# A change to a kernel

A Trainium2 kernel in raw Bass. Each change is traced through the code before it is run; then its result is given, and at the end why.

## The inputs

The reference program's inputs, by name, type and shape:

~~~text
x: float32 [6250, 128]
src: int32 [100000]
dst: int32 [100000]
edge_attr_16: float32 [100000, 16]
L0_gnn_Wq: float32 [128, 128]
L0_gnn_Wk: float32 [128, 128]
L0_gnn_Wv: float32 [128, 128]
L0_gnn_W0: float32 [128, 128]
L0_gnn_ln1_g: float32 [128]
L0_gnn_ln1_b: float32 [128]
L0_gnn_fc1_w: float32 [128, 512]
L0_gnn_fc1_b: float32 [512]
L0_gnn_fc2_w: float32 [512, 128]
L0_gnn_fc2_b: float32 [128]
L0_gnn_ln2_g: float32 [128]
L0_gnn_ln2_b: float32 [128]
L1_gnn_req_emb: float32 [1, 16]
L1_gnn_W1f: float32 [160, 128]
L1_gnn_b1f: float32 [128]
L1_gnn_W2f: float32 [128, 128]
L1_gnn_b2f: float32 [128]
L1_gnn_W1b: float32 [160, 128]
L1_gnn_b1b: float32 [128]
L1_gnn_W2b: float32 [128, 128]
L1_gnn_b2b: float32 [128]
L1_gnn_Wu: float32 [128, 128]
L1_gnn_bu: float32 [128]
L1_gnn_eps: float32 [1]
~~~

## The kernel

This version passes the check below. Parts that the changes do not touch are left out, as marked.

~~~python
from contextlib import ExitStack
import concourse.bass as bass
from concourse import mybir
F32 = mybir.dt.float32
BF16 = mybir.dt.bfloat16
I32 = mybir.dt.int32
ALU = mybir.AluOpType
ACT = mybir.ActivationFunctionType
AX_X = mybir.AxisListType.X
ds = bass.ds
P = 128
N = 6250
D = 128
E = 100000
H = 8
DH = D // H
FF = 512
FC = FF // P
EA = 16
HALF = E // 2
EPS = 1e-5
BIG = 1e30
NT = 125
TILES = N // NT
GRP = 5
GROUPS = TILES // GRP
# ... lines 27 to 30 left out
W = P
G = 14
CH = G * P
NW = N + W
PIECES = ((0, 4), (4, 3), (7, 4), (11, 3))
NP_ = len(PIECES)
PVA = 7
HW = H * G
RING = 4
# ... lines 40 to 44 left out
ITERS0 = -(-(NB0 + N // W - RING) // RING)
assert RING * ITERS0 + RING + 4 <= TE <= P
BLK = -(-HALF // CH)
NB = 2 * BLK
assert NB == NB0
BASE1 = BLK * CH
END1 = BASE1 + HALF
ALL1 = (NB + 1) * CH
ITERS1 = -(-(NB + N // W - RING) // RING)
assert RING * ITERS1 + RING + 4 <= TE <= P
EG = 7
KE = EG * EA
KR = KE - EA
EN = EG * D
NE = G // EG
MAGIC = 1.5 * 2 ** 23
FAR = 1e5
BASE = 8
EP, EQ = 125, 400
def gnn_kernel(nc, x, src, dst, ea, wq, wk, wv, w0, ln1g, ln1b, fc1w, fc1b, fc2w, fc2b, ln2g, ln2b,
               req, w1f, b1f, w2f, b2f, w1b, b1b, w2b, b2b, wu, bu, eps, out):
    with ExitStack() as ctx:
# ... lines 67 to 72 left out
        kv_tab = dram("kv_tab", (N, 2 * D), F32)
        q_tab = dram("q_tab", (NW, D), F32)
        y_tab = dram("y_tab", (2 * N, D), F32)
        d0 = dram("d0", (ALL0 + DC,), F32)
        i0 = dram("i0", (ALL0,), I32)
        d1 = dram("d1", (ALL1,), F32)
        i1 = dram("i1", (ALL1,), I32)
        ea1 = dram("ea1", (ALL1, EA), F32)
        firsts = [dram(f"first{l}", (NB,), F32) for l in range(2)]
        tabs = [dram(f"tab{l}", (TE, 5), I32) for l in range(2)]
        negs = [dram(f"neg{l}", (TE,), F32) for l in range(2)]
        ways = dram("ways", (TE, 2), F32)
        xs = sb("xs", [P, TILES * D])
# ... lines 86 to 90 left out
        w0_sb = sb("w0_sb", [P, D])
        fc1_sb = sb("fc1_sb", [P, FF])
        fc2_sb = sb("fc2_sb", [P, FC, D])
        fc1b_sb = sb("fc1b_sb", [P, FC])
        rows = sb("rows", [P, 5, D])
        w1x = sb("w1x", [P, 2 * D])
        w1blk = sb("w1blk", [KE + 1, 2 * EN])
        w2u = sb("w2u", [P, 3 * D])
        b2col = sb("b2col", [P, 2])
        bucol = sb("bucol", [P, 1])
        dbu = sb("dbu", [2, D])
        epsc = sb("epsc", [P, 1])
        eps_ln = sb("eps_ln", [P, 1])
        tab_sb = [sb(f"tab_sb{l}", [1, 5 * TE], I32) for l in range(2)]
        iters_sb = sb("iters_sb", [1, 4], I32)
# ... lines 106 to 109 left out
        eat = sb("eat", [P, 2 * G * EA])
        eaT = sb("eaT", [KE + 1, 2 * NE * P])
        mark = sb("mark", [P, 4])
        ARENA = 32864
        arena = sb("arena", [P, ARENA])
        top = [0]
        def carve(n, start=None):
            if start is not None:
                top[0] = start
            a = arena[:, top[0]:top[0] + n]
            top[0] += n
            assert top[0] <= ARENA, top[0]
            return a
# ... lines 123 to 128 left out
        idx = carve(RING * G).bitcast(I32)
# ... lines 130 to 151 left out
        w1r = carve(2 * D)[0:EA]
        reql = carve(KE + 1)[0:EA]
        b1row = carve(2 * D)[0:1]
        reql_one = carve(KE + 1)[0:1]
        w2wu = carve(4 * D)
        assert top[0] <= hot0 + 2 * CH
        xT = carve(2 * GRP * P, 0)
# ... lines 159 to 165 stand in the diff
        assert FW >= ALL0 + DC - 1 - E and FW >= BASE1 - HALF
        fill = carve(FW)
        carve(0, small)
        iota_r = carve(64)
        first = carve(NB + 2)
# ... lines 171 to 176 left out
        nTa = carve(GRP * NT, 0)
# ... lines 178 to 186 left out
        yst = carve(2 * GRP * 2 * D)
# ... lines 188 to 193 left out
        idx1 = carve(2 * G).bitcast(I32)
# ... lines 195 to 205 left out
        s_w = sem("s_w"); s_w2 = sem("s_w2"); s_w3 = sem("s_w3"); s_blk = sem("s_blk"); s_dst = sem("s_dst")
        s_x = [sem(f"s_x{k}") for k in range(GROUPS // 2)]
# ... lines 208 to 210 left out
        s_ca = sem("s_ca"); s_cv = sem("s_cv"); s_kvo = [sem(f"s_kvo{k}") for k in range(3)]
        s_pre = sem("s_pre"); s_d0 = sem("s_d0"); s_arr = sem("s_arr"); s_ea = sem("s_ea"); s_eac = sem("s_eac")
        s_first = [sem(f"s_first{l}") for l in range(2)]
        s_tab = sem("s_tab"); s_tabo = [sem(f"s_tabo{l}") for l in range(2)]
        s_tabi = [sem(f"s_tabi{l}") for l in range(2)]
        s_dv = sem("s_dv"); s_wq = sem("s_wq"); s_init = sem("s_init"); s_bank = sem("s_bank"); s_wu = sem("s_wu")
# ... lines 217 to 221 left out
        l_g = [[sem(f"l_g{u}_{k}") for k in range(NP_)] for u in range(RING)]
        l_hot = sem("l_hot"); l_sq = sem("l_sq"); l_hT = sem("l_hT"); l_q = sem("l_q"); l_prod = sem("l_prod")
        l_dif = sem("l_dif"); l_penl = sem("l_penl"); l_dcr = sem("l_dcr"); l_paq = sem("l_paq"); l_paqc = sem("l_paqc")
# ... lines 225 to 235 left out
        n_y = sem("n_y"); n_ys = sem("n_ys"); n_yo = sem("n_yo"); n_yfree = sem("n_yfree")
# ... lines 237 to 241 left out
        m_dcr = sem("m_dcr"); m_sel = sem("m_sel"); m_hot = sem("m_hot"); m_eTp = sem("m_eTp"); m_eT = sem("m_eT"); m_u = sem("m_u")
        m_hid = sem("m_hid"); m_con = sem("m_con"); m_agg = sem("m_agg"); m_acc = sem("m_acc")
        f_o = sem("f_o"); f_r = sem("f_r"); f_x = sem("f_x"); f_tp = sem("f_tp"); f_var = sem("f_var"); f_sd = sem("f_sd")
        f_out = sem("f_out"); f_dma = sem("f_dma")
        block = ctx.enter_context(nc.Block())
# ... lines 247 to 252 stand in the diff
        def bases(eng, *pairs):
            for s_, lag in pairs:
                eng.sem_inc(s_, BASE - lag)
        def counter(eng, name, start):
            c = eng.alloc_register(name)
            eng.reg_mov(c, start)
            return c
        def passes3(eng, one_pass):
            one_pass(0, None, None)
            one_pass(1, 0, None)
            with eng.Fori(0, GROUPS - 2) as i:
                one_pass(i + 2, i + 1, i)
            one_pass(None, GROUPS - 1, GROUPS - 2)
            one_pass(None, None, GROUPS - 1)
# ... lines 267 to 285 left out
        def _(sp):
            for k, w in enumerate((wq, wk, wv)):
                sp.dma_start(wqkv[:, k * D:(k + 1) * D], w).then_inc(s_w, 16)
            x_rows = x.rearrange("(p t) d -> p t d", t=TILES)
            span = 2 * GRP
            for k in range(GROUPS // 2):
                sp.dma_start(v3(xs[:, :], TILES)[0:NT, k * span:(k + 1) * span, :], x_rows[:, k * span:(k + 1) * span, :]).then_inc(s_x[k], 16)
                if k == 0:
                    sp.dma_start(v3(xs[:, :], TILES)[NT:P, :, :], x_rows[0:P - NT, :, :]).then_inc(s_xr, 16)
            one = lambda a: a.rearrange("(a n) -> a n", a=1)
            sp.wait_ge(s_pool, 3)
            sp.dma_start(one(d0[0:1]), fill[0:1, 0:1]).then_inc(s_d0, 16)
            sp.dma_start(one(d0[E + 1:ALL0 + DC]), fill[1:2, 0:ALL0 + DC - 1 - E]).then_inc(s_d0, 16)
            sp.wait_ge(s_pre, 1)
            sp.dma_start(d0[1:1 + E].rearrange("(h p c) -> p h c", h=2, c=EQ), v3(dstf, 2)[0:EP]).then_inc(s_d0, 16)
            sp.wait_ge(s_d0, 48)
            marks = lambda a: a[0:NB * CH].rearrange("(b c) -> b c", c=CH)[:, 0:1]
            sp.dma_start(firsts[0].rearrange("(b c) -> b c", c=1), marks(d0[1:1 + NB * CH]), allow_slow_non_contiguous=True).then_inc(s_first[0], 16)
            gap, tail = BASE1 - HALF, ALL1 - END1
            sp.dma_start(one(d1[HALF:BASE1]), fill[0:1, 0:gap]).then_inc(s_ea, 16)
            sp.dma_start(one(d1[END1:ALL1]), fill[0:1, 0:tail]).then_inc(s_ea, 16)
            for h, b in ((0, 0), (1, BASE1)):
                sp.dma_start(d1[b:b + HALF].rearrange("(p c) -> p c", c=EQ), v3(dstf, 2)[0:EP, h, :]).then_inc(s_ea, 16)
            sp.wait_ge(s_first[0], 16)
            spread = lambda l: sp.dma_start(first[:, 0:NB], firsts[l].rearrange("(a b) -> a b", a=1).to_broadcast([P, NB])).then_inc(s_first[l], 16)
            spread(0)
            sp.dma_start(one(i0[E:ALL0]), fill[2:3, 0:ALL0 - E].bitcast(I32)).then_inc(s_arr, 16)
            sp.dma_start(i0[0:E].rearrange("(h p c) -> p h c", h=2, c=EQ), v3(srci, 2)[0:EP]).then_inc(s_arr, 16)
            sp.dma_start(q_tab[N:NW, :].rearrange("(p a) f -> p (a f)", p=16), fill[4:20, 0:W * D // 16]).then_inc(s_arr, 16)
            sp.dma_start(one(i1[HALF:BASE1]), fill[2:3, 0:gap].bitcast(I32)).then_inc(s_ea, 16)
            sp.dma_start(one(i1[END1:ALL1]), fill[2:3, 0:tail].bitcast(I32)).then_inc(s_ea, 16)
            sp.dma_start(ea1[HALF:BASE1, :].rearrange("(p a) f -> p (a f)", p=16),
# ... lines 318 to 326 stand in the diff
                sp.dma_start(negs[l].rearrange("(p c) -> p c", c=1), tbe[0:TE, 5:6]).then_inc(s_tabo[l], 16)
                if l:
                    sp.dma_start(ways, tbe[0:TE, 7:9]).then_inc(s_tabo[l], 16)
            def load_table(l):
                sp.wait_ge(s_tabo[l], 32 + 16 * l)
                sp.dma_start(tab_sb[l][:, :], tabs[l].rearrange("(a e) f -> a (e f)", a=1)).then_inc(s_tabi[l], 16)
# ... lines 333 to 374 stand in the diff
                off = entry0(chunk, 0, NB * CH)
                sp.dma_start(v3(idx, RING)[:, r, :], by_lane(i0[ds(off, CH)])).then_inc(l_ix[r], 16)
            def load_heads(chunk, r):
                off = entry0(chunk, 0, NB * CH)
                sp.dma_start(v3(dcol, RING)[:, r, 0:G], by_lane(d0[ds(off, CH)])).then_inc(l_ld[r], 16)
                sp.dma_start(v3(dcol, RING)[:, r, G:DC], by_lane(d0[ds(off + G, CH)])[:, 0:2]).then_inc(l_ld[r], 16)
            def load_line(chunk):
                off = entry0(chunk, 0, NB * CH)
                sp.dma_start(dstb, d0[ds(off, DB)].rearrange("(a n) -> a n", a=1).to_broadcast([P, DB])).then_inc(l_db, 16)
# ... lines 384 to 389 stand in the diff
                u = r % 2
                if b_ is not None:
                    sp.wait_ge(s_d0, 48)
                    sp.wait_ge(l_dcr, picked)
                load_heads(new + 2, (r + 2) % RING)
                sp.wait_ge(s_arr, 16 * 3)
                sp.wait_ge(l_ml, ended)
                load_index(new + 4, r)
                sp.wait_ge(s_d0, 48)
                sp.wait_ge(l_hT, formed)
                load_line(new + 3)
                sp.wait_ge(s_arr, 16 * 3)
                sp.wait_ge(l_q, asked)
                load_queries(new + 3, 1 - u)
                for c in (ended, picked, formed):
                    sp.reg_add(c, c, 1)
                sp.reg_add(asked, asked, NP_)
                if r == RING - 1:
                    sp.reg_add(all_i, all_i, 16)
# ... lines 409 to 429 stand in the diff
            passes4(sp, sp_edges, n0, 4)
            for r in range(RING):
                sp.wait_ge(s_init, 3)
                sp.wait_ge(l_ix[r], all_i)
                sp.wait_ge(l_ld[r], all_d if r < 2 else all_f)
            sp.wait_ge(s_init, 3)
            sp.wait_ge(l_db, all_l)
            sp.wait_ge(l_qw[0], all_d)
            sp.wait_ge(l_qw[1], all_e)
            sp.sem_inc(l_over, 1)
# ... lines 440 to 449 stand in the diff
            sp.wait_ge(m_buf, 4)
            n1 = sp.value_load(iters_sb[0:1, 1:2], min_val=1, max_val=ITERS1)
            spent = counter(sp, "spent", BASE + NP_)
            copied = counter(sp, "copied", BASE + 1)
# ... lines 454 to 456 left out
            sp.sem_inc(f_dma, 32)
            eat_s = v3(eat, 2)
            def offset(chunk):
                return sp.value_load(tab_sb[1][0:1, ds(5 * chunk, 1)], min_val=0, max_val=NB * CH)
            def load_attr(chunk, u):
                off = offset(chunk)
                sp.dma_start(eat_s[:, u, :], ea1[ds(off, CH), :].rearrange("(p g) f -> p (g f)", g=G)).then_inc(m_at[u], 16)
            def load_edges(chunk, u):
                off = offset(chunk)
                sp.dma_start(v3(idx1, 2)[:, u, :], i1[ds(off, CH)].rearrange("(p g) -> p g", g=G)).then_inc(m_ix[u], 16)
                sp.dma_start(v3(dcol1, 2)[:, u, :], d1[ds(off, CH)].rearrange("(p g) -> p g", g=G)).then_inc(m_ld[u], 16)
# ... lines 468 to 472 left out
            def sp_msgs(r, new, a_, b_, c_):
                u = r % 2
                if new is not None:
# ... lines 476 to 480 left out
                    sp.reg_add(spent, spent, NP_)
                    sp.reg_add(prepared, prepared, 1)
                if c_ is not None:
                    base = sp.value_load(tab_sb[1][0:1, ds(5 * c_ + 1, 1)], min_val=0, max_val=N - W)
                    sp.wait_ge(f_out, made)
                    sp.wait_ge(f_dma, stored)
                    sp.dma_start(out[ds(base, W), :], v3(fout, 2)[:, 1 - u, :]).then_inc(f_dma, 16)
                    sp.reg_add(made, made, 1)
                    sp.reg_add(stored, stored, 16)
            load_attr(0, 0)
            load_attr(1, 1)
            load_edges(0, 0)
# ... lines 493 to 499 stand in the diff
            g = nc.gpsimd
            g.memset(ident[:, :], 0.0).then_inc(s_const, 1)
            g.memset(ones[:, :], 1.0).then_inc(s_const, 1)
            pool.wait_ge(s_const, 2)
# ... lines 504 to 511 left out
            pool.wait_ge(s_pool, 2)
            g.memset(fill[0:1, :], -1.0).then_inc(s_pool, 1)
            g.iota(iota_r, [[RING, 64]], base=0, channel_multiplier=0, allow_small_or_imprecise_dtypes=True).then_inc(s_pool, 1)
            g.memset(eat[:, :], 0.0)
            g.memset(eaT[:, :], 1.0)
# ... lines 517 to 522 stand in the diff
                pool.wait_ge(s_kvo[k], 32 * len(range(k, GROUPS, KVR)))
            pool.wait_ge(s_d0, 48)
            pool.wait_ge(s_arr, 16 * 3)
            pool.wait_ge(s_ea, 16 * 10)
            pool.wait_ge(s_tabi[0], 32)
            pool.sem_inc(s_init, 1)
            pool.wait_ge(s_init, 3)
            slot_free = counter(pool, "slot_free", BASE - RING + 1)
            landed = counter(pool, "landed", 16)
            n0 = pool.value_load(iters_sb[0:1, 0:1], min_val=1, max_val=ITERS0)
            kv_s = kv.rearrange("p (u g d) -> p u g d", u=RING, g=G)
            def gather_chunk(r):
                pool.wait_ge(s_init, 3)
                pool.wait_ge(l_ix[r], landed)
                pool.wait_ge(l_pvb, slot_free)
                for k, (s0, n) in enumerate(PIECES):
# ... lines 539 to 544 left out
            with pool.Fori(0, n0):
# ... lines 546 to 551 left out
            def pool_pass(new, mid, old):
                if new is not None:
                    pool.wait_ge(n_h1, new + 1)
                    g.tensor_tensor(v3(h1c[:, ds((new % 2) * (GRP * D), GRP * D)], GRP), v3(h1, GRP),
                                    rows[:, 2:3, :].to_broadcast([P, GRP, D]), ALU.add).then_inc(n_h1c, 1)
                if old is not None:
                    pool.wait_ge(n_xT, old + 1)
# ... lines 559 to 565 stand in the diff
            pool.wait_ge(s_tabi[1], 48)
            n1 = pool.value_load(iters_sb[0:1, 1:2], min_val=1, max_val=ITERS1)
            yg_s = yg.rearrange("p (u g d) -> p u g d", u=RING, g=G)
            def gather_edges(r):
                u = r % 2
# ... lines 571 to 573 left out
                for k, (s0, n) in enumerate(PIECES):
                    for t in range(s0, s0 + n):
                        g.indirect_dma_start(yg_s[:, r, t, :], None, y_tab,
# ... lines 577 to 586 left out
                gather_ring()
            pool.wait_ge(m_buf, 4)
            pool.wait_ge(m_ix[0], landed)
            pool.wait_ge(m_ix[1], landed)
            g.memset(mark[:, 1:2], 0.0)
# ... lines 592 to 626 stand in the diff
                    act_first(i + 1)
                if i >= KVR:
                    act.wait_ge(s_kvo[i % KVR], 32 * (i // KVR))
                for t in range(GRP):
                    j = i * GRP + t
# ... lines 632 to 637 stand in the diff
            a.activation(w1blk[KR:KE + 1, :].rearrange("p (k g d) -> p k g d", k=2, g=EG),
                         bank(1)[KR:KE + 1, 0:2 * D].rearrange("p (k d) -> p k d", k=2)[:, :, None, :].to_broadcast([KE + 1 - KR, 2, EG, D]),
                         ACT.Copy).then_inc(s_wcp, 1)
            act.wait_ge(s_wcp, 2)
            for k, w in enumerate((w1f, w1b)):
                act.dma_start(w1blk[KR:KE, (k + 1) * EN - D:(k + 1) * EN], w[D:D + EA, :]).then_inc(s_w3, 16)
# ... lines 644 to 646 left out
            act.wait_ge(s_init, 3)
            act.wait_ge(s_njc, 1)
            n0 = act.value_load(iters_sb[0:1, 0:1], min_val=1, max_val=ITERS0)
            bases(act, (l_penl, 0), (l_paqc, 0), (l_e, 0), (l_cur, 0), (l_avT, 0), (l_sq, 0))
# ... lines 651 to 655 left out
            asked = counter(act, "act_asked", BASE)
            contrib_s = contrib.rearrange("p (u g h w) -> p u g h w", u=2, g=G, h=H)
            def lane_masks(chunk, u, r):
# ... lines 659 to 662 left out
                a.activation(line, line, ACT.Square, bias=njc[:, ds(chunk, 1)]).then_inc(l_sq, 1)
                act.wait_ge(l_sq, plus2)
                if asked_from(chunk):
                    act.wait_ge(l_q, asked)
                a.activation(ucol[:, ds(chunk, 1)], line[:, CH - 1:CH], ACT.Relu, scale=-1.0, bias=1.0)
                a.activation(hotT.rearrange("n (u g e) -> n u g e", u=2, g=G)[:, u, :, :], line.rearrange("n (e g) -> n g e", g=G),
                             ACT.Relu, scale=-1.0, bias=1.0).then_inc(l_hT, 1)
# ... lines 670 to 672 left out
            def penalties(u, r):
# ... lines 674 to 676 left out
                a.activation(v3(penl, RING)[:, r, 0:HW].rearrange("p (h g) -> p h g", h=H)[:, :, 1:G],
                             steps[:, None, 1:G].to_broadcast([P, H, G - 1]), ACT.Copy, scale=-BIG).then_inc(l_penl, 1)
                act.reg_add(plus1, plus1, 1)
            def act_edges(r, new, a_, b_, c_, e_):
                u = r % 2
                if b_ is not None:
                    a.activation(v3(dcr, 2)[:, u, :], v3(dcol, RING)[:, (r + 2) % RING, 1:G + 1], ACT.Identity,
                                 bias=nj[0][:, ds(b_, 1)]).then_inc(l_dcr, 1)
                if c_ is not None:
                    a.activation(uc[:, 1 - u:2 - u], ucol[:, ds(c_, 1)], ACT.Copy)
                    act.wait_ge(l_agg, minus3)
                    a.activation(v3(cur, 2)[:, 1 - u, :], bank(5)[:, 0:RW], ACT.Copy).then_inc(l_cur, 1)
                if e_ is not None:
                    base = act.value_load(tab_sb[0][0:1, ds(5 * e_ + 1, 1)], min_val=0, max_val=N)
                    act.wait_ge(l_ra, minus4)
                    a.activation(nodes[:, ds(base, W)], bank(7)[:, 0:W], ACT.Copy).then_inc(l_avT, 1)
# ... lines 693 to 701 left out
                act.reg_add(asked, asked, NP_)
# ... lines 703 to 705 left out
            act.reg_mov(asked, BASE + NP_)
            passes4(act, act_edges, n0, 4)
# ... lines 708 to 712 left out
            def relu(new, c):
                act.wait_ge(n_f1, new * FC + (c + 1))
                a.activation(v3(ffT, FC)[:, c, :], bank(4 + 2 * (c % 2), 2)[:, 0:GRP * P], ACT.Relu,
                             bias=fc1b_sb[:, c:c + 1]).then_inc(n_f1s, 1)
# ... lines 717 to 720 left out
            def act_pass(new, mid, old):
# ... lines 722 to 744 left out
                if old is not None:
                    act.wait_ge(n_xTp, old + 2)
                    act.wait_ge(n_x1c, old + 1)
                    a.activation(nTx, bank(0, 2)[:, 0:GRP * P], ACT.Copy).then_inc(n_xT, 1)
                    act.wait_ge(n_y, old + 1)
                    act.wait_ge(n_yfree, old + 1)
# ... lines 751 to 757 stand in the diff
            n1 = act.value_load(iters_sb[0:1, 1:2], min_val=1, max_val=ITERS1)
            bases(act, (m_eT, 0), (m_con, 0), (m_dcr, 0), (m_sel, 0), (f_r, 0), (f_sd, 0))
            prev = counter(act, "act_prev", BASE - 1)
            older = counter(act, "act_older", BASE - 2)
            third = counter(act, "act_third", BASE + 3)
# ... lines 763 to 767 left out
            def act_rows(chunk, u, before):
                act.wait_ge(m_ld[u], landed_)
                act.wait_ge(m_hot, before)
                a.activation(dcr1, v3(dcol1, 2)[:, u, :], ACT.Identity, bias=nj[1][:, ds(chunk, 1)]).then_inc(m_dcr, 1)
                a.activation(v3(sel, 2)[:, u, :], way_sb[:, ds(chunk * 2, 2)], ACT.Copy).then_inc(m_sel, 1)
            def act_attr(u, made_):
                act.wait_ge(m_eTp, made_)
                a.activation(v3(eaT, 2)[0:KE, u, :], bank(4)[0:KE, 0:NE * P], ACT.Copy).then_inc(m_eT, 1)
# ... lines 776 to 780 left out
            def act_msgs(r, new, a_, b_, c_):
# ... lines 782 to 792 left out
                if b_ is not None:
# ... lines 794 to 796 left out
                    a.activation(outT, bank(4)[:, NE * P:NE * P + W], ACT.Relu, bias=bucol[:, :]).then_inc(f_r, 1)
# ... lines 798 to 812 left out
        def _(pe):
# ... lines 814 to 818 left out
            def pe_first(i):
# ... lines 820 to 822 left out
                for t in range(GRP):
                    j = i * GRP + t
                    last = tp(bank(0, 2)[:, t * P:t * P + NT], xs[0:NT, j * D:(j + 1) * D], ident[0:NT, 0:NT])
                last.then_inc(s_xTp, 1)
            pe_first(0)
            for i in range(GROUPS):
                if i + 1 < GROUPS:
                    pe_first(i + 1)
                pe.wait_ge(s_xT, i + 1)
                for t in range(GRP):
                    j = i * GRP + t
                    if j >= 6:
                        pe.wait_ge(*((s_cv, vecs(j - 6)) if j % 2 else (s_ca, acts(j - 6))))
                    mm(bank(2 + j % 6)[0:NT, 0:QKV], v3(xT, 2)[:, i % 2, t * P:t * P + NT], wqkv[:, :]).then_inc(s_kv, 1)
            pe.wait_ge(s_ca, acts(TILES - 1))
            pe.wait_ge(s_cv, vecs(TILES - 1))
            pe.wait_ge(s_w2, 16 * (9 + 6 + 5 + 2 * (EG - 1) + 3))
            pe.wait_ge(s_blk, 5)
            for k in range(2):
                last = tp(bank(0)[:, k * D:(k + 1) * D], w2wu[:, k * D:(k + 1) * D], ident[:, :])
            last.then_inc(s_wmm, 1)
            for k in range(2):
                mm(bank(1)[0:KE + 1, k * D:(k + 1) * D], reql[:, :], w1r[:, k * D:(k + 1) * D], start=True, stop=False)
                last = mm(bank(1)[0:KE + 1, k * D:(k + 1) * D], reql_one[:, :], b1row[:, k * D:(k + 1) * D], start=False, stop=True)
            last.then_inc(s_wmm, 1)
            pe.wait_ge(s_wcp, 1)
            for k in range(2):
                mm(bank(2)[:, k * D:(k + 1) * D], w2u[:, k * D:(k + 1) * D], w2wu[:, 2 * D:3 * D])
            mm(bank(3)[0:2, 0:D], b2col[:, :], w2wu[:, 2 * D:3 * D]).then_inc(s_wmm, 1)
            pe.wait_ge(s_init, 3)
            pe.wait_ge(s_wcp, 4)
            n0 = pe.value_load(iters_sb[0:1, 0:1], min_val=1, max_val=ITERS0)
# ... lines 855 to 859 left out
            bases(pe, (l_q, 0), (l_lr, 0), (l_cd, 0), (l_agg, 0), (l_ra, 0))
# ... lines 861 to 867 left out
            def queries(u, k, again):
                s0, n = PIECES[k]
                if k == 0:
                    pe.wait_ge(s_init, 3)
                    pe.wait_ge(l_qw[u], window)
                    pe.wait_ge(l_hT, plus1)
# ... lines 874 to 879 left out
                if k == NP_ - 1:
# ... lines 881 to 883 left out
            def pe_edges(r, new, a_, b_, c_, e_):
# ... lines 885 to 895 left out
                if a_ is not None:
                    pe.wait_ge(s_init, 3)
# ... lines 898 to 936 left out
            def pe_pass(new, mid, old):
# ... lines 938 to 947 left out
                if new is not None:
                    pe.wait_ge(n_aT, new + 1)
                    for t in range(GRP):
                        last = mm(bank(0, 2)[0:NT, t * D:(t + 1) * D], nTa[:, t * NT:(t + 1) * NT], w0_sb[:, :])
                    last.then_inc(n_emb, 1)
                if mid is not None:
# ... lines 954 to 958 left out
                    for t in range(GRP):
                        for c in range(FC):
                            last = mm(bank(2, 2)[:, t * D:(t + 1) * D], v3(ffT, FC)[:, c, t * P:(t + 1) * P], fc2_sb[:, c, :],
                                      start=(c == 0), stop=(c == FC - 1))
                    last.then_inc(n_f2, 1)
                if old is not None:
# ... lines 965 to 969 left out
                    for t in range(GRP):
                        last = mm(bank(4, 3)[:, t * 2 * D:(t + 1) * 2 * D], nTx[:, t * P:(t + 1) * P], w1x[:, :])
                    last.then_inc(n_y, 1)
            pe.sem_inc(n_xTp, 1)
            passes3(pe, pe_pass)
            pe.wait_ge(n_ys, GROUPS + 1)
# ... lines 976 to 978 left out
            pe.wait_ge(s_tabi[1], 48)
            n1 = pe.value_load(iters_sb[0:1, 1:2], min_val=1, max_val=ITERS1)
            bases(pe, (m_eTp, 0), (m_u, 0), (m_agg, 0), (f_o, 0), (f_tp, 0))
# ... lines 982 to 992 left out
            def attr_T(u):
                pe.wait_ge(m_at[u], landed_)
                for k in range(NE):
                    last = tp(bank(4)[0:KE, k * P:(k + 1) * P], eat_s[:, u, k * KE:(k + 1) * KE], ident[:, :])
                last.then_inc(m_eTp, 1)
            def attr(u, j, way):
                s0, n = PIECES[j]
                k, a0 = divmod(s0, EG)
                mm(bank(j)[:, 0:n * D], eaT_s[:, u, k * P:(k + 1) * P], w1blk[:, ds(way + a0 * D, n * D)]).then_inc(m_u, 1)
            def pe_msgs(r, new, a_, b_, c_):
                u = r % 2
                w = 1 - u
                if new is not None:
                    way = pe.value_load(tab_sb[1][0:1, ds(5 * (new + 1) + 3, 1)], min_val=0, max_val=EN)
# ... lines 1007 to 1009 left out
                    for k, (s0, n) in enumerate(PIECES):
# ... lines 1011 to 1013 left out
                        if k == NP_ - 1:
# ... lines 1015 to 1019 left out
                if a_ is not None:
                    base = pe.value_load(tab_sb[1][0:1, ds(5 * a_ + 1, 1)], min_val=0, max_val=N - W)
# ... lines 1022 to 1025 left out
                    mm(to, w2u[:, 0:D], acc1[:, ds(base, W)], start=True, stop=False)
                    mm(to, w2u[:, D:2 * D], acc1[:, ds(base + NW, W)], start=False, stop=False)
                    mm(to, w2u[:, 2 * D:3 * D], nodes[:, ds(base, W)], start=False, stop=False)
                    mm(to, dbu[:, :], deg[0:2, ds(base, W)], start=False, stop=True).then_inc(f_o, 1)
# ... lines 1030 to 1042 left out
            way = pe.value_load(tab_sb[1][0:1, 3:4], min_val=0, max_val=EN)
            pe.wait_ge(m_eT, now)
            for j in range(NP_):
# ... lines 1046 to 1052 left out
        def _(dve):
            v = nc.vector
            tt, ts = v.tensor_tensor, v.tensor_scalar
            link = linker(dve, s_dv)
            v.memset(ps[:, :], 0.0).then_inc(s_bank, 1)
            dve.wait_ge(s_w, 48)
            ts(wqkv[:, 0:D], wqkv[:, 0:D], DH ** -0.5, None, ALU.mult).then_inc(s_wq, 1)
            v.memset(w1blk[:, :], 0.0).then_inc(s_blk, 1)
            v.memset(reql[:, :], 0.0).then_inc(s_blk, 1)
# ... lines 1062 to 1068 stand in the diff
            def chunk_table(l):
                nv, rows_ = NB, TE
                dve.wait_ge(s_first[l], 32)
                v.memset(first[:, 0:1], 0.0)
                link(v.memset(first[:, NB:NB + 1], float(N - 1)))
                link(tt(nch[:, 0:nv], first[:, 1:nv + 1], first[:, 0:nv], ALU.subtract))
                link(ts(nch[:, 0:nv], nch[:, 0:nv], 1.0 / W, -0.5 * (W - 1) / W, ALU.mult, ALU.add))
                v.tensor_copy(spos[:, 0:nv], first[:, 0:nv])
                link(ts(nch[:, 0:nv], nch[:, 0:nv], MAGIC, None, ALU.add))
                link(ts(nch[:, 0:nv], nch[:, 0:nv], -MAGIC, 1.0, ALU.add, ALU.add))
                link(v.tensor_tensor_scan(cum[:, 0:nv], ones[:, 0:nv], nch[:, 0:nv], 0.0, op0=ALU.mult, op1=ALU.add))
                step = float(W)
                link(tt(nch[:, 0:nv], cum[:, 0:nv], nch[:, 0:nv], ALU.subtract))
                link(ts(nch[:, 0:nv], nch[:, 0:nv], -step, None, ALU.mult))
                link(tt(spos[:, 0:nv], spos[:, 0:nv], nch[:, 0:nv], ALU.add))
                link(ts(col[0:1, 0:1], cum[0:1, nv - 1:nv], -float(RING), None, ALU.add))
                link(ts(hotv[0:1, 0:64], iota_r[0:1, :], col[0:1, 0:1], 0.0, ALU.is_lt, ALU.add, accum_out=col[0:1, 1:2]))
                link(v.tensor_copy(iters_sb[0:1, l:l + 1], col[0:1, 1:2]))
# ... lines 1087 to 1089 left out
                link(ts(hotv[0:rows_, 0:nv], cum[0:rows_, 0:nv], k, 0.0, ALU.is_le, ALU.add, accum_out=which))
                link(ts(hotv[0:rows_, 0:nv], iota_row[0:rows_, 0:nv], which, None, ALU.is_equal))
                link(tt(hotv[0:rows_, 0:nv], hotv[0:rows_, 0:nv], spos[0:rows_, 0:nv], ALU.mult))
                link(v.tensor_reduce(off, hotv[0:rows_, 0:nv], AX_X, ALU.add))
                link(ts(tile, k, step, None, ALU.mult))
                link(tt(off, off, tile, ALU.add))
                end = (N, N - 1)[l]
                link(ts(below, which, float(nv), float(2 * E), ALU.is_ge, ALU.mult))
                link(tt(off, off, below, ALU.add))
                link(ts(off, off, float(end), None, ALU.min))
                entry = tbe[0:rows_, 0:5].bitcast(I32)
                if l:
                    link(ts(way, which, float(BLK), None, ALU.is_ge))
                    ts(entry[:, 0:1], which, float(CH), None, ALU.mult)
                    ts(entry[:, 1:2], off, float(N - W), None, ALU.min)
                    v.scalar_tensor_tensor(entry[:, 2:3], way, float(NW), off, ALU.mult, ALU.add)
                    v.tensor_copy(entry[:, 4:5], off)
                    ts(entry[:, 3:4], way, float(EN), None, ALU.mult)
                    ts(tbe[0:rows_, 5:6], off, -1.0, None, ALU.mult)
                    ts(tbe[0:rows_, 7:8], way, -1.0, 1.0, ALU.mult, ALU.add)
                    link(v.tensor_copy(tbe[0:rows_, 8:9], way))
                else:
                    ts(entry[:, 0:1], which, float(CH), None, ALU.mult)
                    v.tensor_copy(entry[:, 1:2], off)
                    ts(entry[:, 2:5], tbe[0:rows_, 10:13], 0.0, None, ALU.mult)
                    link(ts(tbe[0:rows_, 5:6], off, -1.0, None, ALU.mult))
                dve.sem_inc(s_tab, 1)
            kvst_s = kvst.rearrange("p (u t d) -> p u t d", u=KVR, t=GRP)
# ... lines 1118 to 1120 left out
            for i in range(GROUPS):
                if i >= KVR:
                    dve.wait_ge(s_kvo[i % KVR], 32 * (i // KVR))
                for t in range(GRP):
                    j = i * GRP + t
# ... lines 1126 to 1132 stand in the diff
                    chunk_table(1)
            bases(dve, (l_hot, 0), (l_prod, 0), (l_dif, 0), (l_paq, 0), (l_ml, 0), (l_xy, 0), (l_d, 0), (l_pva, 0), (l_pvb, 0), (l_av, 0))
            dve.wait_ge(s_tabi[0], 32)
            ts(njc[:, :], nj[0][:, :], iota_col[:, :], None, ALU.subtract).then_inc(s_njc, 1)
            dve.wait_ge(s_w2, 16 * (23 + 2 * (EG - 1)))
            link(ts(epsc[:, :], epsc[:, :], 1.0, None, ALU.add))
            ts(w2u[:, 2 * D:3 * D], w2wu[:, 2 * D:3 * D], epsc[:, :], None, ALU.mult).then_inc(s_wu, 1)
            dve.wait_ge(s_wu, 1)
            dve.wait_ge(s_init, 3)
            n0 = dve.value_load(iters_sb[0:1, 0:1], min_val=1, max_val=ITERS0)
# ... lines 1143 to 1159 left out
            def steps(u, r):
                dve.wait_ge(s_init, 3)
# ... lines 1162 to 1165 left out
            def lanes(r):
                dve.wait_ge(s_init, 3)
# ... lines 1168 to 1174 left out
            def scores(r, k):
# ... lines 1176 to 1179 left out
                tt(keys, v3(bank(k)[:, 0:n * D], n), keys, ALU.mult).then_inc(l_prod, 1)
# ... lines 1181 to 1183 left out
                if k == NP_ - 1:
# ... lines 1185 to 1209 left out
            def averages(u, r, c_):
                sums = cur_s[:, u, :].rearrange("p (h w) -> p h w", h=H)
                dve.wait_ge(l_cur, minus3)
                if not (type(c_) is int and c_ == 0):
                    dve.wait_ge(l_ra, minus4)
                    dve.wait_ge(l_avT, minus4)
                    link(stt(ctmp[0:1, :].rearrange("p (h w) -> p h w", h=H), bank(7)[0:1, W:W + RW].rearrange("p (h w) -> p h w", h=H),
                             hot_s[0:1, u, 0, 0:1], fac_s[0:1, r, :, None].to_broadcast([1, H, AW]), ALU.mult, ALU.mult))
                    link(tt(cur_s[0:1, u, :], cur_s[0:1, u, :], ctmp[0:1, :], ALU.add))
                link(ts(rden, sums[:, :, DH], 1e-9, None, ALU.add))
                link(v.reciprocal(rden, rden))
                tt(av.rearrange("p (h w) -> p h w", h=H), sums[:, :, 0:DH], rden[:, :, None].to_broadcast([P, H, DH]), ALU.mult).then_inc(l_av, 1)
            def masks(u):
                dve.wait_ge(l_dcr, minus2)
                tt(hot_s[:, u, :, :], iota_row[:, None, :].to_broadcast([P, G, P]), dcr_s[:, u, :, None].to_broadcast([P, G, P]),
                   ALU.is_equal).then_inc(l_hot, 1)
            def weighted(u, r):
                dve.wait_ge(l_e, minus2)
                for s0, s1, done in ((0, PVA, l_pva), (PVA, G, l_pvb)):
                    tt(contrib_s[:, u, s0:s1, :, 0:DH], kv_s[:, r, s0:s1, D:2 * D].rearrange("p g (h w) -> p g h w", h=H),
                       contrib_s[:, u, s0:s1, :, DH:AW].to_broadcast([P, s1 - s0, H, DH]), ALU.mult).then_inc(done, 1)
# ... lines 1231 to 1275 left out
            def scales(norm, done):
                link(v.reciprocal(norm[3], norm[2]))
                v.scalar_tensor_tensor(norm[4], v3(norm[1], GRP)[:, :, 0], -1.0, norm[3], ALU.mult, ALU.mult).then_inc(done, 1)
# ... lines 1279 to 1313 left out
            dve.wait_ge(n_y, GROUPS)
            dve.wait_ge(n_x1c, GROUPS + 1)
# ... lines 1316 to 1318 left out
            dve.wait_ge(s_tabi[1], 48)
# ... lines 1320 to 1347 left out
            def dve_msgs(r, new, a_, b_, c_):
# ... lines 1349 to 1361 left out
                if b_ is not None:
                    base = dve.value_load(tab_sb[1][0:1, ds(5 * b_ + 1, 1)], min_val=0, max_val=N - W)
                    dve.wait_ge(f_r, prev)
                    tt(outT, outT, nodes[:, ds(base, W)], ALU.add).then_inc(f_x, 1)
# ... lines 1366 to 1372 left out
                if c_ is not None:
# ... lines 1374 to 1376 left out
                    ts(v3(fout, 2)[:, w, :], bank(5)[:, 0:D], norm3[1][:, 0:1], norm3[3], ALU.subtract, ALU.mult).then_inc(f_out, 1)
# ... lines 1378 to 1404 left out
~~~

## The check

Each version is built for the chip and then run in the instruction-level simulator with its race detector on. The run must end, and the outputs must be finite and agree with the reference within bounds. A version can fail by a data race, a semaphore race, a deadlock, NaN or inf, wrong values, a read of memory that it has not written, or a refusal by the build. The simulator fills memory that was never written with NaN and refuses most reads of bytes that still belong to an earlier tile.

## Change 1, to the kernel above

~~~diff
--- before.py
+++ after.py
@@ -159,7 +159,7 @@
         KVR = 3
         kvst = carve(KVR * GRP * QKV)
         srci = carve(2 * EQ).bitcast(I32)
-        srcb = carve(EQ).bitcast(I32)
+        srcb = carve(2 * EQ).bitcast(I32)
         dsti = carve(2 * EQ).bitcast(I32)
         dstf = carve(2 * EQ)
         FW = 2304
@@ -247,6 +247,7 @@
         dst_halves = dst.rearrange("(h p c) -> p h c", h=2, c=EQ)
         src_halves = src.rearrange("(h p c) -> p h c", h=2, c=EQ)
         v3 = lambda a, b: a.rearrange("p (b c) -> p b c", b=b)
+        by_row = lambda t, a, n: t[0:N, :].rearrange("(p t) d -> p t d", t=TILES)[:, a:a + n, :]
         acts = lambda j: j // 2 + 1
         vecs = lambda j: (j + 1) // 2
         by_tile = lambda i: nodes[:, 0:N].rearrange("f (p t) -> f t p", t=TILES)[:, ds(i * GRP, GRP), :]
@@ -318,9 +319,9 @@
                          fill[4:20, 0:gap * EA // 16]).then_inc(s_ea, 16)
             sp.dma_start(ea1[END1:ALL1, :].rearrange("(p a) f -> p (a f)", p=16),
                          fill[4:20, 0:tail * EA // 16]).then_inc(s_ea, 16)
-            sp.wait_ge(s_pre, 2)
+            sp.wait_ge(s_pre, 3)
             for h, b in ((0, 0), (1, BASE1)):
-                sp.dma_start(i1[b:b + HALF].rearrange("(p c) -> p c", c=EQ), (v3(srci, 2)[0:EP, 0, :], srcb[0:EP])[h]).then_inc(s_ea, 16)
+                sp.dma_start(i1[b:b + HALF].rearrange("(p c) -> p c", c=EQ), v3(srcb, 2)[0:EP, h, :]).then_inc(s_ea, 16)
             def store_table(l):
                 sp.wait_ge(s_tab, l + 1)
                 sp.dma_start(tabs[l], tbe[0:TE, 0:5].bitcast(I32)).then_inc(s_tabo[l], 16)
@@ -333,42 +334,12 @@
                 sp.dma_start(nj[l][:, :], negs[l].rearrange("(a e) -> a e", a=1).to_broadcast([P, TE])).then_inc(s_tabi[l], 16)
                 if l:
                     sp.dma_start(way_sb[:, :], ways.rearrange("(a e) f -> a (e f)", a=1).to_broadcast([P, 2 * TE])).then_inc(s_tabi[l], 16)
-            by_row = lambda t, a, n: t[0:N, :].rearrange("(p t) d -> p t d", t=TILES)[:, a:a + n, :]
             kvst_s = kvst.rearrange("p (u t d) -> p u t d", u=KVR, t=GRP)
             def store_rows(i):
                 u = i % KVR
                 sp.wait_ge(s_ca, acts(i * GRP + GRP - 1))
                 sp.wait_ge(s_cv, vecs(i * GRP + GRP - 1))
                 sp.dma_start(by_row(kv_tab, i * GRP, GRP), kvst_s[0:NT, u, :, D:QKV]).then_inc(s_kvo[u], 16)
-                sp.dma_start(by_row(q_tab, i * GRP, GRP), kvst_s[0:NT, u, :, 0:D]).then_inc(s_kvo[u], 16)
-            for i in range(GROUPS):
-                store_rows(i)
-                if i == 2:
-                    store_table(0)
-                    sp.wait_ge(s_ea, 16 * 10)
-                    sp.dma_start(firsts[1].rearrange("(b c) -> b c", c=1), marks(d1), allow_slow_non_contiguous=True).then_inc(s_first[1], 16)
-                if i == 3:
-                    load_table(0)
-                    sp.wait_ge(s_first[1], 16)
-                    spread(1)
-                if i == 7:
-                    store_table(1)
-                if i == 8:
-                    load_table(1)
-            sp.wait_ge(s_tabi[0], 32)
-            sp.wait_ge(s_arr, 16 * 3)
-            sp.wait_ge(s_d0, 48)
-            n0 = sp.value_load(iters_sb[0:1, 0:1], min_val=1, max_val=ITERS0)
-            bases(sp, (l_dcr, 0), (l_hT, 0))
-            ended = counter(sp, "ended", BASE + 1)
-            picked = counter(sp, "picked", BASE - 1)
-            formed = counter(sp, "formed", BASE + 3)
-            asked = counter(sp, "asked", BASE + 2 * NP_)
-            all_i = counter(sp, "all_i", 16)
-            all_d = counter(sp, "all_d", 32)
-            all_e = counter(sp, "all_e", 16)
-            all_f = counter(sp, "all_f", 0)
-            all_l = counter(sp, "all_l", 48)
             entry0 = lambda chunk, f, top_: sp.value_load(tab_sb[0][0:1, ds(5 * chunk + f, 1)], min_val=0, max_val=top_)
             by_lane = lambda a: a.rearrange("(p g) -> p g", g=G)
             def load_index(chunk, r):
@@ -384,6 +355,39 @@
             def load_queries(chunk, u):
                 base = entry0(chunk, 1, N)
                 sp.dma_start(v3(qwin, 2)[:, u, :], q_tab[ds(base, W), :]).then_inc(l_qw[u], 16)
+            def first_loads():
+                sp.wait_ge(s_tabi[0], 32)
+                sp.wait_ge(s_arr, 16 * 3)
+                sp.wait_ge(s_d0, 48)
+                for c in range(RING):
+                    load_index(c, c)
+                for c in range(2):
+                    load_heads(c, c)
+                load_line(0)
+            for i in range(GROUPS):
+                store_rows(i)
+                if i == 6:
+                    first_loads()
+                if i == 2:
+                    sp.wait_ge(s_ea, 16 * 10)
+                    sp.dma_start(firsts[1].rearrange("(b c) -> b c", c=1), marks(d1), allow_slow_non_contiguous=True).then_inc(s_first[1], 16)
+                if i == 4:
+                    store_table(0)
+                    sp.wait_ge(s_first[1], 16)
+                    spread(1)
+                if i == 5:
+                    load_table(0)
+            n0 = sp.value_load(iters_sb[0:1, 0:1], min_val=1, max_val=ITERS0)
+            bases(sp, (l_dcr, 0), (l_hT, 0))
+            ended = counter(sp, "ended", BASE + 1)
+            picked = counter(sp, "picked", BASE - 1)
+            formed = counter(sp, "formed", BASE + 3)
+            asked = counter(sp, "asked", BASE + 2 * NP_)
+            all_i = counter(sp, "all_i", 16)
+            all_d = counter(sp, "all_d", 32)
+            all_e = counter(sp, "all_e", 16)
+            all_f = counter(sp, "all_f", 0)
+            all_l = counter(sp, "all_l", 48)
             def sp_edges(r, new, a_, b_, c_, e_):
                 if new is None:
                     return
@@ -409,21 +413,18 @@
                     sp.reg_add(all_l, all_l, 64)
                     for c in (all_d, all_e, all_f):
                         sp.reg_add(c, c, 32)
-            for c in range(RING):
-                load_index(c, c)
-            for c in range(2):
-                load_heads(c, c)
-            load_line(0)
             for k in range(3):
                 sp.wait_ge(s_kvo[k], 32 * len(range(k, GROUPS, KVR)))
+            sp.sem_inc(s_init, 1)
             for c in range(2):
                 load_queries(c, c)
-            sp.sem_inc(s_init, 1)
             for c in range(2):
                 sp.wait_ge(l_hT, BASE + 1 + c)
                 load_line(c + 1)
             sp.wait_ge(l_q, BASE + NP_)
             load_queries(2, 0)
+            store_table(1)
+            load_table(1)
             for h in range(2):
                 sp.dma_start(ea1[h * BASE1:h * BASE1 + HALF, :].rearrange("(p c) f -> p (c f)", p=EP),
                              ea[h * HALF:(h + 1) * HALF, :].rearrange("(p c) f -> p (c f)", p=EP)).then_inc(s_eac, 16)
@@ -440,10 +441,9 @@
             sp.sem_inc(n_yfree, 2)
             with sp.Fori(0, GROUPS) as i:
                 sp.wait_ge(n_ys, i + 2)
-                for h in range(2):
-                    sp.dma_start(y_tab[h * N:(h + 1) * N, :].rearrange("(p t) d -> p t d", t=TILES)[:, ds(i * GRP, GRP), :],
-                                 v3(yst[:, ds((i % 2) * (GRP * 2 * D), GRP * 2 * D)], GRP)[0:NT, :, h * D:(h + 1) * D]).then_inc(n_yo, 16)
-                sp.wait_ge(n_yo, 32 * i + 32)
+                sp.dma_start(y_tab.rearrange("(p t w) d -> p t (w d)", t=TILES, w=2)[:, ds(i * GRP, GRP), :],
+                             v3(yst[:, ds((i % 2) * (GRP * 2 * D), GRP * 2 * D)], GRP)[0:NT, :, :]).then_inc(n_yo, 16)
+                sp.wait_ge(n_yo, 16 * i + 16)
                 sp.sem_inc(n_yfree, 1)
             sp.wait_ge(s_eac, 32)
             sp.wait_ge(s_tabi[1], 48)
@@ -493,7 +493,7 @@
             load_edges(1, 1)
             next_attr(2, 0)
             passes4(sp, sp_msgs, n1)
-            sp.wait_ge(n_yo, 32 * GROUPS)
+            sp.wait_ge(n_yo, 16 * GROUPS)
             sp.wait_ge(f_dma, stored)
         @block.gpsimd
         def _(pool):
@@ -517,6 +517,29 @@
             g.memset(xb, 0.0)
             g.memset(yb, -BIG)
             g.memset(penl, -BIG).then_inc(s_init, 1)
+            row = lambda t: t.rearrange("(a n) -> a n", a=1)
+            pool.dma_start(w0_sb[:, :], w0).then_inc(s_w2, 16)
+            pool.dma_start(fc1_sb[:, :], fc1w).then_inc(s_w2, 16)
+            pool.dma_start(fc2_sb[:, :, :], fc2w.rearrange("(c p) d -> p c d", p=P)).then_inc(s_w2, 16)
+            pool.dma_start(fc1b_sb[:, :], fc1b.rearrange("(c p) -> p c", p=P), allow_slow_non_contiguous=True).then_inc(s_w2, 16)
+            for k, t in enumerate((ln1g, ln1b, fc2b, ln2g, ln2b)):
+                pool.dma_start(rows[:, k, :], row(t).to_broadcast([P, D])).then_inc(s_w2, 16)
+            for k, (w, b) in enumerate(((w1f, b1f), (w1b, b1b))):
+                pool.dma_start(w1x[:, k * D:(k + 1) * D], w[0:D, :]).then_inc(s_w2, 16)
+                pool.dma_start(w1r[:, k * D:(k + 1) * D], w[D + EA:D + 2 * EA, :]).then_inc(s_w2, 16)
+                pool.dma_start(b1row[:, k * D:(k + 1) * D], row(b)).then_inc(s_w2, 16)
+            for k, w in enumerate((w2f, w2b, wu)):
+                pool.dma_start(w2wu[:, k * D:(k + 1) * D], w).then_inc(s_w2, 16)
+            pool.dma_start(bucol[:, :], bu.rearrange("(p a) -> p a", a=1)).then_inc(s_w2, 16)
+            pool.dma_start(epsc[:, :], row(eps).to_broadcast([P, 1])).then_inc(s_w2, 16)
+            pool.wait_ge(s_blk, 3)
+            for k, w in enumerate((w1f, w1b)):
+                for t in range(EG - 1):
+                    pool.dma_start(w1blk[t * EA:(t + 1) * EA, k * EN + t * D:k * EN + (t + 1) * D],
+                                  w[D:D + EA, :]).then_inc(s_w2, 16)
+            pool.dma_start(reql[:, KE:KE + 1], req.rearrange("a f -> f a"), allow_slow_non_contiguous=True).then_inc(s_w2, 16)
+            pool.dma_start(b2col[:, 0:1], b2f.rearrange("(p a) -> p a", a=1)).then_inc(s_w2, 16)
+            pool.dma_start(b2col[:, 1:2], b2b.rearrange("(p a) -> p a", a=1)).then_inc(s_w2, 16)
             pool.wait_ge(s_ca, acts(TILES - 1))
             pool.wait_ge(s_cv, vecs(TILES - 1))
             for k in range(KVR):
@@ -559,7 +582,7 @@
                     g.tensor_copy(by_tile(old), v3(nTx, GRP)[:, :, 0:NT]).then_inc(n_x1c, 1)
             pool.sem_inc(n_x1c, 1)
             passes3(pool, pool_pass)
-            pool.wait_ge(n_yo, 32 * GROUPS)
+            pool.wait_ge(n_yo, 16 * GROUPS)
             pool.wait_ge(m_buf, 4)
             pool.reg_mov(slot_free, BASE - RING + 1)
             pool.reg_mov(landed, 16)
@@ -592,35 +615,16 @@
         @block.scalar
         def _(act):
             a = nc.scalar
-            row = lambda t: t.rearrange("(a n) -> a n", a=1)
             act.dma_start(v3(dsti, 2)[0:EP], dst_halves).then_inc(s_dst, 16)
             act.dma_start(v3(srci, 2)[0:EP], src_halves).then_inc(s_dst, 16)
-            act.dma_start(w0_sb[:, :], w0).then_inc(s_w2, 16)
-            act.dma_start(fc1_sb[:, :], fc1w).then_inc(s_w2, 16)
-            act.dma_start(fc2_sb[:, :, :], fc2w.rearrange("(c p) d -> p c d", p=P)).then_inc(s_w2, 16)
-            act.dma_start(fc1b_sb[:, :], fc1b.rearrange("(c p) -> p c", p=P), allow_slow_non_contiguous=True).then_inc(s_w2, 16)
-            for k, t in enumerate((ln1g, ln1b, fc2b, ln2g, ln2b)):
-                act.dma_start(rows[:, k, :], row(t).to_broadcast([P, D])).then_inc(s_w2, 16)
-            for k, (w, b) in enumerate(((w1f, b1f), (w1b, b1b))):
-                act.dma_start(w1x[:, k * D:(k + 1) * D], w[0:D, :]).then_inc(s_w2, 16)
-                act.dma_start(w1r[:, k * D:(k + 1) * D], w[D + EA:D + 2 * EA, :]).then_inc(s_w2, 16)
-                act.dma_start(b1row[:, k * D:(k + 1) * D], row(b)).then_inc(s_w2, 16)
-            for k, w in enumerate((w2f, w2b, wu)):
-                act.dma_start(w2wu[:, k * D:(k + 1) * D], w).then_inc(s_w2, 16)
-            act.dma_start(bucol[:, :], bu.rearrange("(p a) -> p a", a=1)).then_inc(s_w2, 16)
-            act.dma_start(epsc[:, :], row(eps).to_broadcast([P, 1])).then_inc(s_w2, 16)
-            act.wait_ge(s_blk, 3)
-            for k, w in enumerate((w1f, w1b)):
-                for t in range(EG - 1):
-                    act.dma_start(w1blk[t * EA:(t + 1) * EA, k * EN + t * D:k * EN + (t + 1) * D],
-                                  w[D:D + EA, :]).then_inc(s_w2, 16)
-            act.dma_start(reql[:, KE:KE + 1], req.rearrange("a f -> f a"), allow_slow_non_contiguous=True).then_inc(s_w2, 16)
-            act.dma_start(b2col[:, 0:1], b2f.rearrange("(p a) -> p a", a=1)).then_inc(s_w2, 16)
-            act.dma_start(b2col[:, 1:2], b2b.rearrange("(p a) -> p a", a=1)).then_inc(s_w2, 16)
             kvst_s = kvst.rearrange("p (u t d) -> p u t d", u=KVR, t=GRP)
             def act_first(i):
                 act.wait_ge(s_xTp, i + 1)
                 a.activation(v3(xT, 2)[:, i % 2, :], bank(0, 2)[:, 0:GRP * P], ACT.Copy).then_inc(s_xT, 1)
+            def store_queries(i):
+                act.wait_ge(s_ca, acts(i * GRP + GRP - 1))
+                act.wait_ge(s_cv, vecs(i * GRP + GRP - 1))
+                act.dma_start(by_row(q_tab, i * GRP, GRP), kvst_s[0:NT, i % KVR, :, 0:D]).then_inc(s_kvo[i % KVR], 16)
             act_first(0)
             for i in range(GROUPS):
                 if i + 1 < GROUPS:
@@ -632,6 +636,9 @@
                     if j % 2 == 0:
                         act.wait_ge(s_kv, j + 1)
                         a.activation(kvst_s[0:NT, i % KVR, t, :], bank(2 + j % 6)[0:NT, 0:QKV], ACT.Copy).then_inc(s_ca, 1)
+                if i:
+                    store_queries(i - 1)
+            store_queries(GROUPS - 1)
             act.wait_ge(s_wmm, 1)
             a.activation(w2u[:, 0:2 * D], bank(0)[:, 0:2 * D], ACT.Copy).then_inc(s_wcp, 1)
             act.wait_ge(s_wmm, 2)
@@ -751,7 +758,7 @@
                     a.activation(yst[:, ds((old % 2) * (GRP * 2 * D), GRP * 2 * D)], bank(4, 3)[:, 0:GRP * 2 * D], ACT.Copy).then_inc(n_ys, 1)
             act.sem_inc(n_ys, 1)
             passes3(act, act_pass)
-            act.wait_ge(n_yo, 32 * GROUPS)
+            act.wait_ge(n_yo, 16 * GROUPS)
             a.activation(mark[:, 3:4], eps_ln[:, :], ACT.Copy).then_inc(m_buf, 1)
             act.wait_ge(m_buf, 4)
             act.wait_ge(s_tabi[1], 48)
@@ -1062,7 +1069,8 @@
             v.memset(b2col[:, :], 0.0).then_inc(s_blk, 1)
             dve.wait_ge(s_dst, 32)
             v.tensor_copy(dstf[0:EP], dsti[0:EP]).then_inc(s_pre, 1)
-            ts(srcb[0:EP], v3(srci, 2)[0:EP, 1, :], float(N), None, ALU.add).then_inc(s_pre, 1)
+            ts(v3(srcb, 2)[0:EP, 0, :], v3(srci, 2)[0:EP, 0, :], 2.0, None, ALU.mult).then_inc(s_pre, 1)
+            ts(v3(srcb, 2)[0:EP, 1, :], v3(srci, 2)[0:EP, 1, :], 2.0, 1.0, ALU.mult, ALU.add).then_inc(s_pre, 1)
             link(v.memset(reql_one[:, :], 0.0))
             v.memset(reql_one[:, KE:], 1.0).then_inc(s_blk, 1)
             v.memset(eps_ln[:, :], EPS).then_inc(s_blk, 1)
@@ -1126,7 +1134,7 @@
                     if j % 2:
                         dve.wait_ge(s_kv, j + 1)
                         v.tensor_copy(kvst_s[0:NT, i % KVR, t, :], bank(2 + j % 6)[0:NT, 0:QKV]).then_inc(s_cv, 1)
-                if i == 1:
+                if i == 3:
                     chunk_table(0)
                 if i == 6:
                     dve.wait_ge(s_tabo[0], 32)
~~~

### Trace

1. Hunks in order.
 - `srcb` doubles to 2*EQ words, so `fill` moves up the arena.
 - `by_row` moves to the shared scope.
 - i1 is stored from `v3(srcb, 2)` after `s_pre` 3.
 - On SP, the q_tab stores leave `store_rows`; `first_loads` (idx, dcol, dstb) is called at i == 6; table 0 is stored at i == 4 and loaded at i == 5; table 1 moves past `load_queries(2, 0)`; `s_init` is raised before the first query loads.
 - y_tab is stored by one interleaved DMA, and the `n_yo` counts halve.
 - The weight loads (`s_w2`) move from ACT to Pool.
 - ACT gains `store_queries`.
 - DVE computes 2*src and 2*src+1, and runs chunk_table(0) at i == 3.

2. Arena growth. From `xT = carve(..., 0)`: 1280 + 5760 + 800 + 800 + 800 + 800 + 2304 = 12544 words, against 12144 before and ARENA 32864. No space refusal arises. `carve(0, small)` resets the cursor, so `iota_r` and `first` do not move. Which edge-phase buffers lie under words 12144 to 12544 is in left-out lines 123 to 151. The fill reads end with `s_d0`, `s_arr` and `s_ea`. `s_ea` 160 is awaited at i == 2, and the other two inside `first_loads`, so later users on SP follow those reads.

3. Does the new index match the new y_tab? The store uses `"(p t w) d -> p t (w d)"` with t=50, w=2. Since 12500 = 125*50*2, node p*50+t and way w go to row 2*node+w. In yst each t holds 256 words, way 0 then way 1, which is the (w d) order. The index is `2.0` mult for half 0, and `2.0, 1.0, mult, add` for half 1. The largest is 2*6249+1 = 12499, inside 12500. VectorE computes in fp32, and the Trainium skill calls integers exact below 2^24. The mapping agrees.

4. Are the bytes ready? `dve.wait_ge(s_dst, 32)` covers both int loads. The copy raises `s_pre` to 1, the two `ts` to 2 and 3, all on one engine. SP waits 3 before the i1 stores, and both srcb halves are covered. `s_ea` DMAs: d1 gap, tail and two halves (4), i1 gap and tail (2), ea1 gap and tail (2), i1 halves (2), total 10, which matches 160.

5. Pool weight loads. Counts: 4+5 = 9, then 6, 3+2 = 5, 12, 3; total 35 = 9+6+5+12+3, and DVE's 23+12 is also 35. Pool waits `s_blk` 3 before writing w1blk, reql and b2col. The printed DVE order w1blk, reql, b2col gives 3 after exactly those memsets. Could Pool wait for ever? DVE reaches b2col after `s_w` 48, which SP issues at its start. ACT lost its own `s_blk` wait, yet writes w1blk only after `s_wmm` 2, which PE raises after `s_blk` 5 and `s_w2`. Rows KR=96 upward are ACT's and rows 0 to 95 are the DMAs'. The order survives. `row` is now defined on Pool, and no printed ACT line uses it afterwards.

6. Shared `s_kvo`. First trip: group 3 on ACT and DVE waits `s_kvo[0]` 32, made of SP's kv store of group 0 (16) and ACT's q store of group 0 (16). Could group 3's store supply either 16 early? `store_rows(3)` and `store_queries(3)` both wait for group 3's `s_ca` and `s_cv`, which come after the 32 wait. ACT issues `store_queries(0)` at the end of i=1, ahead of its wait at i=3. Middle: i=6 needs 64, and group 3's query store goes out at the end of i=4. Last: `store_queries(9)` follows the loop; index 0 has groups 0, 3, 6, 9, hence 128. Neither an ambiguous wait nor a cycle appears.

7. Table 0 timing. DVE runs chunk_table(0) after group 3; it needs `s_first[0]` 32, and `spread(0)` is issued before SP's loop. SP at i=4 stores group 4's rows, then waits `s_tab` 1 before it stores table 0. `spread(1)` overwrites `first` only after that wait, so chunk_table(0) has finished reading. DVE at i=6 waits `s_tabo[0]` 32 and `s_first[1]` 32, both produced by SP at i=4, which needs DVE only up to group 4. SP at i=5 loads table 0; at i=6 `s_tabi[0]` 32 is reached by that load. No cycle.

8. Is `first_loads` early enough to hit live bytes? It writes idx, dcol and dstb while DVE may still be in chunk_table(1) and xT is live. Formerly these loads followed the `s_ca` and `s_cv` of group 9, and `store_table(1)`'s wait for `s_tab` 2. However, the old loads were already issued before the `s_kvo` waits, beside stores reading kvst and PE's w2wu reads, so in the passing version those regions had to be apart. What is newly concurrent includes xT (words 0 to 1279) and the `small` scratch. `idx` is carved after lines 123 to 128; where those and `small` sit is left out, so an overlap is neither shown nor excluded. Source data is safe: i0 by `s_arr` 48, d0 by `s_d0` 48, tab_sb by `s_tabi[0]` 32.

9. Initial counts. l_ix[r] 16 each, l_ld[0..1] 32, and l_db: load_line(0), then two more, gives 48 = `all_l`. These match the unchanged counters. `n0` is read after the waits in `first_loads`. `entry0`, `by_lane` and the loaders are defined before the loop that calls them.

10. `s_init` before `load_queries`. s_init 3 = penl memset + Pool + SP. PE's `queries` waits both `s_init` 3 and `l_qw[u]`, so qwin is read after landing. q_tab is complete through the `s_kvo` waits, its tail through `s_arr`.

11. Late table 1. `store_table(1)` now follows `l_hT` BASE+2 and `l_q` BASE+NP_, so edge work is already running when SP's DMA reads `tbe`. The old load_table(1) wait on `s_tabo[1]` 48 stood before SP's `s_init`; now nothing holds the first chunks' edge-phase writers back until that read ends. If `tbe` is carved in `small` over an edge buffer, this is a race; its declaration is left out. No printed edge-phase line writes `tbe`. Deadlock? DVE raises `s_tab` to 2 before its edge phase, and every printed wait on `s_tabi[1]` stands in a later phase, so none holds back the edge work SP needs. tabs, negs and ways make 48.

12. `n_yo`. One DMA per trip: waits 16, 32 up to 160, and the end waits on SP, Pool and ACT are 160. A matching wait in a left-out line would not have changed; none is printed.

13. Weighing. Counts, indices and orders close on the printed lines. The riskiest access is the late read of `tbe`, with the early load into dstb next; both depend on unseen carving. The load's sources close with `sp.wait_ge(s_tabi[0], 32)` and its two companions, and the table's landing with `load_table`'s wait for 48. The forecast is a pass, with a data race on a reused arena region as the main alternative.

Verdict before the run: it passes the check (chance of passing: 62 in 100).

### Result

The version passed the check. It also gave the right result on a Trainium2 chip.

## Why change 1 passed

A near version failed with a data race:

~~~text
RaceCondition: Single-core race (core 0)
READ(arena) without proper synchronization with prior op WRITE(arena) which is DVE instruction #8, but this READ is only synchronized with DVE instructions through #7. The current op is SDMA packets on HWDGE queue of SP (qSPDynamicHW) engines 0,1,2,3,4 (#26 on engine 0).
Prior Instruction I-5571 : DVE TensorScalarPtr out=[dt.int32@arena_set+8240:[[32864, 125], [1, 400]]] in=[dt.int32@arena_set+7440:[[32864, 125], [1, 400]], 2, 1] op0=AluOpType.mult reverse0=False op1=AluOpType.add reverse1=False apply_transpose=False is_tensor_scalar_addr=False is_scalar_tensor_tensor=False is_tensor_tensor_scan=False negate_second_output=False  update:S[s_pre]++1
[cut]
~~~

From that version to this one:

~~~diff
--- before.py
+++ after.py
@@ -320,5 +320,5 @@
             sp.dma_start(ea1[END1:ALL1, :].rearrange("(p a) f -> p (a f)", p=16),
                          fill[4:20, 0:tail * EA // 16]).then_inc(s_ea, 16)
-            sp.wait_ge(s_pre, 2)
+            sp.wait_ge(s_pre, 3)
             for h, b in ((0, 0), (1, BASE1)):
                 sp.dma_start(i1[b:b + HALF].rearrange("(p c) -> p c", c=EQ), v3(srcb, 2)[0:EP, h, :]).then_inc(s_ea, 16)
~~~

The change turns one source-index write into two. DVE now issues the `dstf` copy, then `ts(... 2.0, None, ALU.mult)` for half 0, then `ts(... 2.0, 1.0, ALU.mult, ALU.add)` for half 1. Each carries `.then_inc(s_pre, 1)`. The two `i1` stores on SP read the two halves of `srcb`, and the second half is complete only at the third increment; the line that holds this is `sp.wait_ge(s_pre, 3)`. The printed code has only these three increments, so a value of 3 cannot be met without the last write.

The near version kept `sp.wait_ge(s_pre, 2)`. Its message names the unordered write, I-5571, with 2 for mult and 1 for add and output at arena word 8240. The carves give the same place: xT 1280, kvst 5760 and srci 800 put `srcb` at 7840 and its second half 400 words on. The read was ordered with DVE only through #7, while the write is #8.

Before the change 2 was enough, because half 0 came straight from `srci` and the second increment was the single `srcb` write.

The rule comes from the code and the message: where only a wait orders the read, it must cover every producer of the bytes read. The near version was not run on a chip.

The trace in hindsight. Step 4 decided it: it assigned values 1, 2 and 3 to the three DVE instructions and required 3 before both halves are read, which is exactly what the near version lacked. Step 13 ranked the reads and writes of `tbe` and `dstb` as riskier.

Step 7 says of `s_tabo[0]` 32 and `s_first[1]` 32 "both produced by SP at i=4". Of the second, 16 comes from the `firsts[1]` store at i == 2 and 16 from `spread(1)` at i == 4. Its conclusion of no cycle stands.

Steps 2, 8 and 11 rested on left-out carves. The run reported no race on those regions, and the chip run gave the right result.

To carry over. When a change splits one producer into several that raise the same semaphore, recount the increments and check that the reader's wait is at least the value after the last write of the bytes it reads.
